# A change to a kernel

A Trainium2 kernel in raw Bass. Each change is traced through the code before it is run; then its result is given, and at the end why.

## The inputs

From the reference program:

~~~python
kernel_name = 'mk_seq_postln_d1_jaxref_r8_f21b35'
~~~

The reference program's inputs, by name, type and shape:

~~~text
L0_attn_x: float32 [8, 512, 128]
L0_attn_Wq: float32 [128, 128]
L0_attn_bq: float32 [128]
L0_attn_Wk: float32 [128, 128]
L0_attn_bk: float32 [128]
L0_attn_Wv: float32 [128, 128]
L0_attn_bv: float32 [128]
L0_attn_Wo: float32 [128, 128]
L0_attn_bo: float32 [128]
L0_ffn_wf: float32 [128, 128]
L0_ffn_uf: float32 [128, 128]
L0_ffn_bf: float32 [128]
L0_ffn_wi: float32 [128, 128]
L0_ffn_ui: float32 [128, 128]
L0_ffn_bi: float32 [128]
L0_ffn_wc: float32 [128, 128]
L0_ffn_uc: float32 [128, 128]
L0_ffn_bc: float32 [128]
L0_ffn_wo: float32 [128, 128]
L0_ffn_uo: float32 [128, 128]
L0_ffn_bo: float32 [128]
L0_ffn_in_c: float32 [128]
~~~

## The kernel

This version passes the check below.

~~~python
from contextlib import ExitStack
import concourse.bass as bass
from concourse import mybir
ALU = mybir.AluOpType
ACT = mybir.ActivationFunctionType
F32 = mybir.dt.float32
F32R = mybir.dt.float32r
T = 8
N = 512
D = 128
C = N // D
DZ = D + 1
H_TILES = 4
DVE_AHEAD, POOL_AHEAD, ACT_AHEAD = 2, 3, 5
WC = 2
DVE_NORM = [1,1,1,1,1,1,1,3]
LN_EPS = 1e-5
Z_EPS = 1e-6
WK_T, WQ_T = range(2)
WV, WO_T = range(2)
GATES = 3
BQ, BF, BI, BC, C0, BV = range(6)
COLS = 6
BK_ROW, BOUT_ROW = range(2)
HIGH, LOW, ONE = 0, 32, 64
WARM_UP = 8
def build(nc, x, xt, w_kq, w_vo_in, w_gate, w_out, rows, att_row, out):
    with ExitStack() as ctx:
        def sb(name, shape, dt=F32):
            return ctx.enter_context(nc.sbuf_tensor(name, shape, dt))
        def bank(name):
            return ctx.enter_context(nc.psum_tensor(name, [D, N], F32))
        def sem(name):
            return ctx.enter_context(nc.semaphore(name))
        x_rows = sb("x_rows", [D, T, C, D])
        x_cols = sb("x_cols", [D, T, C, D])
        wkq = sb("wkq", [D, 2 * D + COLS])
        wvo_in = sb("wvo_in", [D, 2, D])
        wgate = sb("wgate", [D, 2 * GATES, D])
        wout = sb("wout", [D, 2, D])
        col = wkq[:, 2 * D:]
        row = sb("row", [LOW + 1, 2, D])
        batt = sb("batt", [D, D])
        ident = sb("ident", [D, D])
        ones_r = sb("ones_r", [D, D], F32R)
        minus_half = sb("minus_half", [D, C])
        minus_one = sb("minus_one", [D, 1])
        half_b = sb("half_b", [D, 2])
        s0 = sb("s0", [D, 1])
        first_b = sb("first_b", [D, GATES])
        wgate_hi = sb("wgate_hi", [D, 2 * GATES, D], F32R)
        wgate_lo = sb("wgate_lo", [D, 2 * GATES, D], F32R)
        uo_half = sb("uo_half", [D, D])
        bv_wide = sb("bv_wide", [D, D])
        w_vo = sb("w_vo", [D, D])
        bias_z = sb("bias_z", [D, DZ])
        eps_z = sb("eps_z", [D, DZ])
        row_hi = sb("row_hi", [LOW + 1, 2, D], F32R)
        row_parts = sb("row_parts", [D, 2, D], F32R)
        table = sb("table", [D, 1])
        k_exp = sb("k_exp", [D, 2, C, D])
        k_rows = sb("k_rows", [D, 2, C, D])
        q_exp = sb("q_exp", [D, 2, N])
        q_relu = sb("q_relu", [D, 2, N])
        q_cols = sb("q_cols", [D, 2, C, D])
        k_pair = sb("k_pair", [D, 2, D])
        k_sum = sb("k_sum", [D, 2, D])
        xk = sb("xk", [D, 2, D])
        kvo = sb("kvo", [D, 2, DZ])
        z_inv = sb("z_inv", [D, 2, C])
        x1 = sb("x1", [D, T, C, D])
        stats = sb("stats", [D, 2 * T, C, 6])
        mean_var = sb("mean_var", [D, 2 * T, C, 2])
        var_eps = sb("var_eps", [D, 2 * T, C])
        rstd = sb("rstd", [D, 2 * T, C])
        shift = sb("shift", [D, T, C])
        x1_cols = sb("x1_cols", [D, T, C, D])
        x1_hi = sb("x1_hi", [D, 2, N], F32R)
        x1_lo = sb("x1_lo", [D, 2, N], F32R)
        th_f = sb("th_f", [D, N])
        th_i = sb("th_i", [D, N])
        th_c = sb("th_c", [D, N])
        keep = sb("keep", [D, N])
        new = sb("new", [D, N])
        s = sb("s", [D, 2, C, D])
        s_hi = sb("s_hi", [D, 2, N], F32R)
        s_lo = sb("s_lo", [D, 2, N], F32R)
        h_rows = sb("h_rows", [D, H_TILES, C, D])
        ps_k, ps_q = bank("ps_k"), bank("ps_q")
        ps_f, ps_i, ps_c = bank("ps_f"), bank("ps_i"), bank("ps_c")
        ps_x1 = bank("ps_x1")
        ps_ctx = ctx.enter_context(nc.psum_tensor("ps_ctx", [D, 2, N], F32))
        ctx_view = ps_ctx[:, :, 0:2 * DZ].rearrange("p b (c d) -> p b c d", d=DZ)
        small = ps_ctx[:, 1, 2 * DZ:3 * DZ]
        out_banks = [ps_k[:], ps_q[:], ps_ctx[:, 0, :], ps_ctx[:, 1, :], ps_x1[:], ps_f[:], ps_i[:], ps_c[:]]
        kq_in, vo_in, gate_in, out_in = sem("kq_in"), sem("vo_in"), sem("gate_in"), sem("out_in")
        row_in, batt_in = sem("row_in"), sem("batt_in")
        x_rows_in = [sem(f"x_rows_in{t}") for t in range(T)]
        x_cols_in = [sem(f"x_cols_in{t}") for t in range(T)]
        ident_ok, ones_ok, minus_one_ok, pool_c = sem("ident_ok"), sem("ones_ok"), sem("minus_one_ok"), sem("pool_c")
        vecs_ok, rows_ok, eps_z_ok, dve_c = sem("vecs_ok"), sem("rows_ok"), sem("eps_z_ok"), sem("dve_c")
        split_hi, split_lo = sem("split_hi"), sem("split_lo")
        setup_mm, bias_z_ok, w_vo_ok, first_b_ok = sem("setup_mm"), sem("bias_z_ok"), sem("w_vo_ok"), sem("first_b_ok")
        k_mm, k_exp_ok, k_ok = sem("k_mm"), sem("k_exp_ok"), sem("k_ok")
        q_mm, q_exp_ok, q_relu_ok, q_ok = sem("q_mm"), sem("q_exp_ok"), sem("q_relu_ok"), sem("q_ok")
        k_pair_ok, k_sum_ok, xk_mm, xk_ok = sem("k_pair_ok"), sem("k_sum_ok"), sem("xk_mm"), sem("xk_ok")
        kvo_mm, kvo_ok = sem("kvo_mm"), sem("kvo_ok")
        ctx_mm, z_ok, y_ok = sem("ctx_mm"), sem("z_ok"), sem("y_ok")
        y_small_ok = sem("y_small_ok")
        st_ok, agg_ok, var_ok, rstd_ok, x1_ok = sem("st_ok"), sem("agg_ok"), sem("var_ok"), sem("rstd_ok"), sem("x1_ok")
        shift_ok = sem("shift_ok")
        x1t_mm, x1c_ok, x1hi_ok, x1lo_ok = sem("x1t_mm"), sem("x1c_ok"), sem("x1hi_ok"), sem("x1lo_ok")
        f_mm, i_mm, c_mm = sem("f_mm"), sem("i_mm"), sem("c_mm")
        f_ok, i_ok, c_ok = sem("f_ok"), sem("i_ok"), sem("c_ok")
        keep_ok, new_ok, s_ok, shi_ok, slo_ok = sem("keep_ok"), sem("new_ok"), sem("s_ok"), sem("shi_ok"), sem("slo_ok")
        out_mm, h_ok, w_ok, y2_ok, stored = sem("out_mm"), sem("h_ok"), sem("w_ok"), sem("y2_ok"), sem("stored")
        y2_act_ok, wp_ok = sem("y2_act_ok"), sem("wp_ok")
        block = ctx.enter_context(nc.Block())
        def rows_of(dram, t):
            return dram[t].rearrange("(p c) d -> p c d", c=C)
        def periods():
            def inside(v):
                return v if 0 <= v < T else None
            for n in range(T + 2):
                yield inside(n + 1), inside(n), inside(n - 1), inside(n - 2)
        @block.sync
        def _(sp):
            sp.dma_start(x_cols[:, 0], xt[0]).then_inc(x_cols_in[0], 16)
            sp.dma_start(row[:], rows.partition_broadcast(LOW + 1)).then_inc(row_in, 16)
            sp.dma_start(wvo_in[:], w_vo_in).then_inc(vo_in, 16)
            sp.dma_start(x_rows[:, 0], rows_of(x, 0)).then_inc(x_rows_in[0], 16)
            sp.dma_start(batt[:], att_row.partition_broadcast(D)).then_inc(batt_in, 16)
            sp.dma_start(wgate[:], w_gate).then_inc(gate_in, 16)
            for t in range(1, T):
                sp.dma_start(x_cols[:, t], xt[t]).then_inc(x_cols_in[t], 16)
                sp.dma_start(x_rows[:, t], rows_of(x, t)).then_inc(x_rows_in[t], 16)
                if t == 1:
                    sp.dma_start(wout[:], w_out).then_inc(out_in, 16)
            for t in range(T):
                sp.wait_ge(y2_ok, sum(DVE_NORM[:t + 1]))
                sp.wait_ge(y2_act_ok, t + 1)
                sp.dma_start(rows_of(out, t), x1[:, t]).then_inc(stored, 16)
            sp.wait_ge(stored, 16 * T)
        @block.gpsimd
        def _(pool):
            nc.gpsimd.memset(minus_one[:], -1.0).then_inc(minus_one_ok, 1)
            nc.gpsimd.memset(ident[:], 0.0).then_inc(pool_c, 1)
            nc.gpsimd.memset(minus_half[:], -0.5).then_inc(pool_c, 1)
            pool.wait_ge(pool_c, 2)
            nc.gpsimd.affine_select(out=ident[:], in_=ident[:], compare_op=ALU.not_equal, fill=1.0, base=0,
                                    pattern=[[-1, D]], channel_multiplier=1).then_inc(ident_ok, 1)
            def key_sums(a):
                pool.wait_ge(k_ok, a + 1)
                if a >= 1:
                    pool.wait_ge(k_sum_ok, a)
                nc.gpsimd.tensor_tensor(k_pair[:], k_rows[:, a % 2, 0:2], k_rows[:, a % 2, 2:4], ALU.add).then_inc(k_pair_ok, 1)
                pool.wait_ge(k_pair_ok, a + 1)
                if a >= 2:
                    pool.wait_ge(kvo_mm, a - 1)
                nc.gpsimd.tensor_tensor(k_sum[:, a % 2], k_pair[:, 0], k_pair[:, 1], ALU.add).then_inc(k_sum_ok, 1)
            def reciprocal_root(n):
                pool.wait_ge(var_ok, n + 1)
                nc.gpsimd.tensor_tensor(rstd[:, n], var_eps[:, n], minus_half[:], ALU.pow).then_inc(rstd_ok, 1)
            def second_residual(t):
                pool.wait_ge(h_ok, t + 1)
                nc.gpsimd.tensor_tensor(x1[:, t, WC:], x1[:, t, WC:], h_rows[:, t % H_TILES, WC:], ALU.add).then_inc(wp_ok, 1)
            key_sums(0)
            for k, a, b, t in periods():
                if t is not None and t >= 1:
                    pool.wait_ge(shi_ok, t)
                    nc.gpsimd.tensor_tensor(s_lo[:, (t - 1) % 2], s[:, (t - 1) % 2].rearrange("p c d -> p (c d)"),
                                            s_hi[:, (t - 1) % 2].bitcast(F32), ALU.subtract).then_inc(slo_ok, 1)
                if b is not None:
                    reciprocal_root(b)
                if k is not None:
                    key_sums(k)
            for t in range(POOL_AHEAD):
                second_residual(t)
            for t in range(T):
                reciprocal_root(T + t)
                if t + POOL_AHEAD < T:
                    second_residual(t + POOL_AHEAD)
        @block.tensor
        def _(pe):
            def warm_up():
                pe.wait_ge(ones_ok, 1)
                for _ in range(WARM_UP):
                    nc.tensor.matmul(ps_f[:], ones_r[:], ones_r[:].unsqueeze(1).to_broadcast([D, C, D]),
                                     start=True, stop=True)
            def keys(a):
                if a == 0:
                    pe.wait_ge(kq_in, 16)
                pe.wait_ge(x_cols_in[a], 16)
                if a >= 1:
                    pe.wait_ge(k_exp_ok, a)
                    pe.wait_ge(k_ok, a)
                for c in range(C):
                    nc.tensor.matmul(ps_k[:, c * D:(c + 1) * D], x_cols[:, a, c], wkq[:, WK_T * D:(WK_T + 1) * D],
                                     start=(c == 0), stop=False, skip_group_check=True)
                if a == 0:
                    pe.wait_ge(rows_ok, 1)
                nc.tensor.matmul(ps_k[:], ones_r[:], row_parts[:, BK_ROW].unsqueeze(1).to_broadcast([D, C, D]),
                                 start=False, stop=True, skip_group_check=True).then_inc(k_mm, 1)
            def queries(a):
                if a >= 1:
                    pe.wait_ge(q_relu_ok, a)
                nc.tensor.matmul(ps_q[:], wkq[:, WQ_T * D:(WQ_T + 1) * D], x_cols[:, a].rearrange("p c d -> p (c d)"),
                                 start=True, stop=True).then_inc(q_mm, 1)
            def keys_x(a):
                pe.wait_ge(x_rows_in[a], 16)
                pe.wait_ge(k_ok, a + 1)
                if a >= 1:
                    pe.wait_ge(y_small_ok, a)
                for c in range(C):
                    mm = nc.tensor.matmul(small[:, 0:D], x_rows[:, a, c], k_rows[:, a % 2, c],
                                          start=(c == 0), stop=(c == C - 1))
                mm.then_inc(xk_mm, 1)
            def key_values(a):
                if a == 0:
                    pe.wait_ge(bias_z_ok, 1)
                    pe.wait_ge(w_vo_ok, 1)
                pe.wait_ge(k_sum_ok, a + 1)
                pe.wait_ge(xk_ok, a + 1)
                nc.tensor.matmul(small[:], k_sum[:, a % 2], bias_z[:], start=True, stop=False, skip_group_check=True)
                nc.tensor.matmul(small[:, 0:D], xk[:, a % 2], w_vo[:], start=False, stop=True,
                                 skip_group_check=True).then_inc(kvo_mm, 1)
            def context(b):
                pe.wait_ge(q_ok, b + 1)
                pe.wait_ge(kvo_ok, b + 1)
                if b >= 1:
                    pe.wait_ge(y_ok, b)
                for c in range(C):
                    mm = nc.tensor.matmul(ctx_view[:, c // 2, c % 2], q_cols[:, b % 2, c], kvo[:, b % 2],
                                          start=True, stop=True, skip_group_check=True)
                mm.then_inc(ctx_mm, 1)
            def x1_turned(b):
                if b == 0:
                    pe.wait_ge(ident_ok, 1)
                pe.wait_ge(x1_ok, b + 1)
                if b >= 1:
                    pe.wait_ge(x1c_ok, b)
                for c in range(C):
                    mm = nc.tensor.transpose(ps_x1[:, c * D:(c + 1) * D], x1[:, b, c], ident[:])
                mm.then_inc(x1t_mm, 1)
            gates = [(ps_f, f_ok, f_mm), (ps_i, i_ok, i_mm), (ps_c, c_ok, c_mm)]
            def gate_x_high(g, t):
                ps, used, _ = gates[g]
                if t == 0:
                    pe.wait_ge(split_lo, 1)
                if t >= 1:
                    pe.wait_ge(used, t)
                pe.wait_ge(x1hi_ok, t + 1)
                nc.tensor.matmul(ps[:], wgate_hi[:, g], x1_hi[:, t % 2], start=True, stop=False)
                nc.tensor.matmul(ps[:], wgate_lo[:, g], x1_hi[:, t % 2], start=False, stop=False)
            def gate_x_low(g, t):
                ps, _, done = gates[g]
                pe.wait_ge(x1lo_ok, t + 1)
                mm = nc.tensor.matmul(ps[:], wgate_hi[:, g], x1_lo[:, t % 2], start=False, stop=(t == 0))
                if t == 0:
                    mm.then_inc(done, 1)
            def gate_s_high(g, t):
                ps, u, last = gates[g][0], GATES + g, (t - 1) % 2
                pe.wait_ge(shi_ok, t)
                nc.tensor.matmul(ps[:], wgate_hi[:, u], s_hi[:, last], start=False, stop=False)
                nc.tensor.matmul(ps[:], wgate_lo[:, u], s_hi[:, last], start=False, stop=False)
            def gate_s_low(g, t):
                ps, _, done = gates[g]
                pe.wait_ge(slo_ok, t)
                nc.tensor.matmul(ps[:], wgate_hi[:, GATES + g], s_lo[:, (t - 1) % 2], start=False, stop=True).then_inc(done, 1)
            def gate_s(g, t):
                if t >= 1:
                    gate_s_high(g, t)
                    gate_s_low(g, t)
            def out_x(t):
                ps = out_banks[t]
                if t == 0:
                    pe.wait_ge(out_in, 16)
                    pe.wait_ge(k_ok, T)
                if t < 3:
                    pe.wait_ge(x1c_ok, t + 1)
                if t == 1:
                    pe.wait_ge(q_relu_ok, T)
                if t == 2:
                    pe.wait_ge(y_ok, T)
                    pe.wait_ge(y_small_ok, T)
                if t == 4:
                    pe.wait_ge(x1c_ok, T)
                if t >= T - GATES:
                    pe.wait_ge([f_ok, i_ok, c_ok][t - (T - GATES)], T)
                for c in range(C):
                    nc.tensor.matmul(ps[:, c * D:(c + 1) * D], x1_cols[:, t, c], wout[:, 0],
                                     start=(c == 0), stop=False, skip_group_check=True)
                nc.tensor.matmul(ps, ones_r[:], row_parts[:, BOUT_ROW].unsqueeze(1).to_broadcast([D, C, D]),
                                 start=False, stop=False, skip_group_check=True)
            def out_s(t):
                if t == 0:
                    pe.wait_ge(s_ok, T)
                for c in range(C):
                    mm = nc.tensor.matmul(out_banks[t][:, c * D:(c + 1) * D], s[:, (T - 1) % 2, c], uo_half[:],
                                          start=False, stop=(c == C - 1), skip_group_check=True)
                mm.then_inc(out_mm, 1)
            def setup_attention():
                pe.wait_ge(vo_in, 16)
                nc.tensor.matmul(ps_i[:, 0:D], wvo_in[:, WV], wvo_in[:, WO_T], start=True, stop=True,
                                 skip_group_check=True).then_inc(setup_mm, 1)
                pe.wait_ge(vecs_ok, 1)
                nc.tensor.matmul(ps_x1[:, 0:D], bv_wide[:], wvo_in[:, WO_T], start=True, stop=True,
                                 skip_group_check=True).then_inc(setup_mm, 1)
            def setup_gates():
                pe.wait_ge(gate_in, 16)
                for g in range(GATES):
                    mm = nc.tensor.matmul(ps_c[:, g:g + 1], wgate[:, GATES + g], col[:, C0:C0 + 1],
                                          start=True, stop=True, skip_group_check=True)
                mm.then_inc(setup_mm, 1)
            warm_up()
            keys(0)
            queries(0)
            setup_attention()
            for k, a, b, t in periods():
                if a == 0:
                    keys_x(a)
                    keys(k)
                    key_values(a)
                    context(a)
                    queries(k)
                    continue
                if k is not None:
                    keys(k)
                    if a == 1:
                        keys_x(a)
                    queries(k)
                if a == T - 1:
                    out_x(0)
                if t == T - 2:
                    out_x(1)
                if t == T - 1:
                    out_x(3)
                    for g in range(GATES):
                        gate_x_high(g, t)
                        gate_s_high(g, t)
                        gate_x_low(g, t)
                        if g == 0:
                            continue
                        if g == 1:
                            gate_s_low(0, t)
                        gate_s_low(g, t)
                    continue
                if t is not None:
                    for g in range(GATES):
                        gate_x_high(g, t)
                        gate_x_low(g, t)
                if a is not None and a > 1:
                    keys_x(a)
                if t == T - 2:
                    gate_s_high(0, t)
                    gate_s_high(1, t)
                    gate_s_low(0, t)
                    gate_s_low(1, t)
                elif t is not None:
                    gate_s(0, t)
                if a is not None:
                    key_values(a)
                    if a == 1:
                        setup_gates()
                if t is not None:
                    if t < T - 2:
                        gate_s(1, t)
                    gate_s(2, t)
                if a is not None:
                    context(a)
                if t == T - 2:
                    out_x(2)
                if b is not None:
                    x1_turned(b)
            out_x(4)
            for t in range(T):
                if t >= 5:
                    out_x(t)
                out_s(t)
        @block.scalar
        def _(act):
            act.dma_start(wkq[:], w_kq).then_inc(kq_in, 16)
            act.wait_ge(minus_one_ok, 1)
            nc.scalar.activation(table[:], minus_one[:], ACT.Exp)
            def key_exp(a):
                act.wait_ge(k_mm, a + 1)
                nc.scalar.activation(k_exp[:, a % 2].rearrange("p c d -> p (c d)"), ps_k[:], ACT.Exp,
                                     bias=minus_one[:, 0:1]).then_inc(k_exp_ok, 1)
            def query_exp(a):
                act.wait_ge(q_mm, a + 1)
                nc.scalar.activation(q_exp[:, a % 2], ps_q[:], ACT.Exp, bias=col[:, BQ:BQ + 1]).then_inc(q_exp_ok, 1)
                nc.scalar.activation(q_relu[:, a % 2], ps_q[:], ACT.Relu, bias=col[:, BQ:BQ + 1]).then_inc(q_relu_ok, 1)
            def tanh(ps, done, t, made, out_tile, scale, bias, ok):
                act.wait_ge(done, t + 1)
                if t >= 1:
                    act.wait_ge(made, t)
                nc.scalar.activation(out_tile[:], ps[:], ACT.Tanh, bias=bias, scale=scale).then_inc(ok, 1)
            def normalise(t):
                act.wait_ge(shift_ok, t + 1)
                for c in range(DVE_NORM[t], C):
                    ins = nc.scalar.activation(x1[:, t, c], x1[:, t, c], ACT.Identity, bias=shift[:, t, c:c + 1],
                                               scale=rstd[:, T + t, c:c + 1])
                ins.then_inc(y2_act_ok, 1)
            def xk_copy(a):
                act.wait_ge(xk_mm, a + 1)
                nc.scalar.activation(xk[:, a % 2], small[:, 0:D], ACT.Copy).then_inc(xk_ok, 1)
            def x1_high(b):
                act.wait_ge(x1t_mm, b + 1)
                nc.scalar.activation(x1_hi[:, b % 2], ps_x1[:], ACT.Copy).then_inc(x1hi_ok, 1)
            def x1_whole(b):
                act.wait_ge(x1lo_ok, b + 1)
                nc.scalar.activation(x1_cols[:, b].rearrange("p c d -> p (c d)"), ps_x1[:],
                                     ACT.Copy).then_inc(x1c_ok, 1)
            act.wait_ge(kq_in, 16)
            key_exp(0)
            query_exp(0)
            act.wait_ge(setup_mm, 1)
            nc.scalar.activation(w_vo[:], ps_i[:, 0:D], ACT.Copy).then_inc(w_vo_ok, 1)
            for k, a, b, t in periods():
                if a == 0:
                    xk_copy(a)
                if k is not None:
                    key_exp(k)
                if a == 1:
                    xk_copy(a)
                if t is not None and t >= 1:
                    act.wait_ge(s_ok, t)
                    nc.scalar.activation(s_hi[:, (t - 1) % 2], s[:, (t - 1) % 2].rearrange("p c d -> p (c d)"),
                                         ACT.Copy).then_inc(shi_ok, 1)
                if t is not None:
                    x1_whole(t)
                if k is not None:
                    query_exp(k)
                if a == 0:
                    act.wait_ge(gate_in, 16)
                    nc.scalar.activation(wgate_hi[:, 0:GATES], wgate[:, 0:GATES], ACT.Copy)
                    nc.scalar.activation(wgate_hi[:, GATES:2 * GATES], wgate[:, GATES:2 * GATES], ACT.Copy,
                                         scale=0.5).then_inc(split_hi, 1)
                if a is not None and a > 1:
                    xk_copy(a)
                if t is not None:
                    tanh(ps_f, f_mm, t, keep_ok, th_f, 0.5, half_b[:, 0:1] if t else first_b[:, 0:1], f_ok)
                    tanh(ps_i, i_mm, t, new_ok, th_i, 0.5, half_b[:, 1:2] if t else first_b[:, 1:2], i_ok)
                    tanh(ps_c, c_mm, t, new_ok, th_c, 1.0, col[:, BC:BC + 1] if t else first_b[:, 2:3], c_ok)
                if b is not None:
                    x1_high(b)
            for t in range(T + ACT_AHEAD):
                if t < T:
                    act.wait_ge(out_mm, t + 1)
                    if t >= H_TILES:
                        act.wait_ge(w_ok, t - H_TILES + 1)
                        act.wait_ge(wp_ok, t - H_TILES + 1)
                    nc.scalar.activation(h_rows[:, t % H_TILES].rearrange("p c d -> p (c d)"), out_banks[t],
                                         ACT.Tanh).then_inc(h_ok, 1)
                if t >= ACT_AHEAD:
                    normalise(t - ACT_AHEAD)
        @block.vector
        def _(dve):
            def setup():
                nc.vector.memset(ones_r[:].bitcast(F32), 1.0).then_inc(ones_ok, 1)
                nc.vector.memset(row_parts[:].bitcast(F32), 0.0).then_inc(dve_c, 1)
                nc.vector.memset(bias_z[:], 1.0).then_inc(dve_c, 1)
                nc.vector.memset(eps_z[:], Z_EPS).then_inc(dve_c, 1)
                dve.wait_ge(dve_c, 3)
                nc.vector.memset(row_parts[ONE:ONE + 1, BK_ROW].bitcast(F32), 1.0).then_inc(dve_c, 1)
                dve.wait_ge(dve_c, 4)
                dve.wait_ge(row_in, 16)
                nc.vector.tensor_copy(row_hi[LOW:LOW + 1], row[LOW:LOW + 1]).then_inc(dve_c, 1)
                nc.vector.tensor_copy(row_parts[HIGH:HIGH + 1], row[HIGH:HIGH + 1]).then_inc(dve_c, 1)
                dve.wait_ge(dve_c, 6)
                nc.vector.tensor_tensor(row_parts[LOW:LOW + 1], row[LOW:LOW + 1], row_hi[LOW:LOW + 1].bitcast(F32),
                                        ALU.subtract).then_inc(rows_ok, 1)
                dve.wait_ge(kq_in, 16)
                dve.wait_ge(ones_ok, 1)
                nc.vector.tensor_scalar(bv_wide[:], ones_r[:].bitcast(F32), col[:, BV:BV + 1], None,
                                        ALU.mult).then_inc(vecs_ok, 1)
                nc.vector.tensor_scalar(half_b[:], col[:, BF:BI + 1], 0.5, None, ALU.mult).then_inc(dve_c, 1)
                nc.vector.tensor_scalar(s0[:], col[:, C0:C0 + 1], 2.0, None, ALU.mult).then_inc(dve_c, 1)
                dve.wait_ge(batt_in, 16)
                nc.vector.tensor_scalar(eps_z[:, 0:D], batt[:], Z_EPS, None, ALU.mult).then_inc(eps_z_ok, 1)
            def setup_products():
                dve.wait_ge(setup_mm, 2)
                nc.vector.tensor_tensor(bias_z[:, 0:D], ps_x1[:, 0:D], batt[:], ALU.add).then_inc(bias_z_ok, 1)
            def first_biases():
                dve.wait_ge(setup_mm, 3)
                nc.vector.tensor_tensor(first_b[:], ps_c[:, 0:GATES], col[:, BF:BC + 1], ALU.add).then_inc(first_b_ok, 1)
                dve.wait_ge(first_b_ok, 1)
                nc.vector.tensor_scalar(first_b[:, 0:2], first_b[:, 0:2], 0.5, None, ALU.mult).then_inc(first_b_ok, 1)
            def split_low():
                dve.wait_ge(split_hi, 1)
                nc.vector.tensor_tensor(wgate_lo[:, 0:GATES], wgate[:, 0:GATES], wgate_hi[:, 0:GATES].bitcast(F32),
                                        ALU.subtract)
                g = slice(GATES, 2 * GATES)
                nc.vector.scalar_tensor_tensor(
                    wgate_lo[:, g].rearrange("p g d -> p (g d)"), wgate[:, g].rearrange("p g d -> p (g d)"), 0.5,
                    wgate_hi[:, g].rearrange("p g d -> p (g d)").bitcast(F32), ALU.mult, ALU.subtract).then_inc(split_lo, 1)
                dve.wait_ge(out_in, 16)
                nc.vector.tensor_scalar(uo_half[:], wout[:, 1], 0.5, None, ALU.mult).then_inc(dve_c, 1)
            def statistics(n, tile):
                for c in range(C):
                    st = nc.vector.bn_stats(stats[:, n, c], tile[:, c])
                st.then_inc(st_ok, 1)
            def moments(n):
                dve.wait_ge(st_ok, n + 1)
                for c in range(C):
                    ag = nc.vector.bn_aggr(mean_var[:, n, c], stats[:, n, c])
                ag.then_inc(agg_ok, 1)
            def variance(n):
                dve.wait_ge(agg_ok, n + 1)
                nc.vector.tensor_scalar(var_eps[:, n], mean_var[:, n, :, 1], LN_EPS, None, ALU.add).then_inc(var_ok, 1)
            def normalise(n, tile, done, chunks):
                dve.wait_ge(rstd_ok, n + 1)
                for c in range(chunks):
                    ins = nc.vector.tensor_scalar(tile[:, c], tile[:, c], mean_var[:, n, c, 0:1], rstd[:, n, c:c + 1],
                                                  ALU.subtract, ALU.mult)
                ins.then_inc(done, 1)
            def reciprocal_z(b):
                dve.wait_ge(ctx_mm, b + 1)
                nc.vector.reciprocal(z_inv[:, b % 2].rearrange("p (b c) -> p b c", c=2),
                                     ctx_view[:, :, :, D]).then_inc(z_ok, 1)
            def residual(b, chunks, done):
                dve.wait_ge(z_ok, b + 1)
                for c in chunks:
                    ins = nc.vector.scalar_tensor_tensor(x1[:, b, c], ctx_view[:, c // 2, c % 2, 0:D],
                                                         z_inv[:, b % 2, c:c + 1], x_rows[:, b, c, 0:D], ALU.mult, ALU.add)
                ins.then_inc(done, 1)
            def x1_low(b):
                dve.wait_ge(x1hi_ok, b + 1)
                nc.vector.tensor_tensor(x1_lo[:, b % 2], ps_x1[:], x1_hi[:, b % 2].bitcast(F32),
                                        ALU.subtract).then_inc(x1lo_ok, 1)
            def key_max(a):
                dve.wait_ge(k_exp_ok, a + 1)
                nc.vector.scalar_tensor_tensor(k_rows[:, a % 2], k_exp[:, a % 2], 1.0,
                                               ps_k[:].rearrange("p (c d) -> p c d", d=D), ALU.min,
                                               ALU.max).then_inc(k_ok, 1)
            def query_sum(a):
                dve.wait_ge(q_exp_ok, a + 1)
                dve.wait_ge(q_relu_ok, a + 1)
                nc.vector.scalar_tensor_tensor(q_cols[:, a % 2].rearrange("p c d -> p (c d)"), q_exp[:, a % 2], 1.0,
                                               q_relu[:, a % 2], ALU.min, ALU.add).then_inc(q_ok, 1)
            def key_values(a):
                if a == 0:
                    dve.wait_ge(eps_z_ok, 1)
                dve.wait_ge(kvo_mm, a + 1)
                nc.vector.tensor_tensor(kvo[:, a % 2], small[:], eps_z[:], ALU.add).then_inc(kvo_ok, 1)
            setup()
            key_max(0)
            setup_products()
            query_sum(0)
            for k, a, b, t in periods():
                if a == 0:
                    key_values(a)
                    key_max(k)
                    continue
                if b is not None:
                    reciprocal_z(b)
                    residual(b, range(C // 2, C), y_small_ok)
                    residual(b, range(C // 2), y_ok)
                    dve.wait_ge(y_ok, b + 1)
                    dve.wait_ge(y_small_ok, b + 1)
                    statistics(b, x1[:, b])
                    moments(b)
                    variance(b)
                if a == 1:
                    query_sum(a)
                if k is not None:
                    key_max(k)
                    if a > 1:
                        query_sum(k)
                if a is not None:
                    key_values(a)
                if b is not None:
                    normalise(b, x1[:, b], x1_ok, C)
                if a == 1:
                    split_low()
                    first_biases()
                    query_sum(k)
                if t is not None:
                    dve.wait_ge(f_ok, t + 1)
                    if t == 0:
                        nc.vector.tensor_scalar(keep[:], th_f[:], 1.0, s0[:, 0:1], ALU.add, ALU.mult).then_inc(keep_ok, 1)
                    else:
                        nc.vector.scalar_tensor_tensor(keep[:], th_f[:], 1.0, s[:, (t - 1) % 2].rearrange("p c d -> p (c d)"),
                                                       ALU.add, ALU.mult).then_inc(keep_ok, 1)
                    dve.wait_ge(i_ok, t + 1)
                    dve.wait_ge(c_ok, t + 1)
                    nc.vector.scalar_tensor_tensor(new[:], th_i[:], 1.0, th_c[:], ALU.add, ALU.mult).then_inc(new_ok, 1)
                    dve.wait_ge(keep_ok, t + 1)
                    dve.wait_ge(new_ok, t + 1)
                    nc.vector.scalar_tensor_tensor(s[:, t % 2].rearrange("p c d -> p (c d)"), keep[:], 0.5, new[:],
                                                   ALU.mult, ALU.add).then_inc(s_ok, 1)
                if b is not None:
                    x1_low(b)
            def second_residual(t):
                dve.wait_ge(h_ok, t + 1)
                nc.vector.tensor_tensor(x1[:, t, 0:WC], x1[:, t, 0:WC], h_rows[:, t % H_TILES, 0:WC], ALU.add).then_inc(w_ok, 1)
            def second_normalise(t):
                dve.wait_ge(rstd_ok, T + t + 1)
                nc.vector.scalar_tensor_tensor(shift[:, t], mean_var[:, T + t, :, 0], -1.0, rstd[:, T + t],
                                               ALU.mult, ALU.mult).then_inc(shift_ok, 1)
                for c in range(DVE_NORM[t]):
                    nc.vector.tensor_scalar(x1[:, t, c], x1[:, t, c], mean_var[:, T + t, c, 0:1], rstd[:, T + t, c:c + 1],
                                            ALU.subtract, ALU.mult).then_inc(y2_ok, 1)
            for t in range(DVE_AHEAD):
                second_residual(t)
            for t in range(T):
                dve.wait_ge(w_ok, t + 1)
                dve.wait_ge(wp_ok, t + 1)
                statistics(T + t, x1[:, t])
                if t + DVE_AHEAD < T:
                    second_residual(t + DVE_AHEAD)
                moments(T + t)
                if 1 <= t < T - 1:
                    second_normalise(t - 1)
                variance(T + t)
            second_normalise(T - 2)
            second_normalise(T - 1)
def kernel(**inputs):
    import numpy as np
    import concourse.bacc as bacc
    from concourse.bass_utils import run_bass_kernel_spmd
    i = {name.removeprefix("L0_"): np.asarray(a) for name, a in inputs.items()}
    x = np.ascontiguousarray(i["attn_x"])
    xt = np.ascontiguousarray(x.reshape(T, D, C, D).transpose(0, 3, 2, 1))
    def packed(*mats):
        return np.ascontiguousarray(np.stack(mats, axis=1))
    cols = packed(i["attn_bq"], i["ffn_bf"], i["ffn_bi"], i["ffn_bc"], i["ffn_in_c"], i["attn_bv"])
    arrays = {
        "x": x,
        "xt": xt,
        "w_kq": np.ascontiguousarray(np.concatenate([i["attn_Wk"].T, i["attn_Wq"].T, cols], axis=1)),
        "w_vo_in": packed(i["attn_Wv"], i["attn_Wo"].T),
        "w_gate": packed(*(i["ffn_" + n].T for n in ("wf", "wi", "wc", "uf", "ui", "uc"))),
        "w_out": packed(i["ffn_wo"].T, i["ffn_uo"].T),
        "rows": np.ascontiguousarray(np.stack([i["attn_bk"], i["ffn_bo"]])),
        "att_row": i["attn_bo"],
    }
    nc = bacc.Bacc("TRN2", target_bir_lowering=False, num_devices=1)
    aps = [nc.dram_tensor(n, a.shape, F32, kind="ExternalInput").ap() for n, a in arrays.items()]
    out = nc.dram_tensor("out", (T, N, D), F32, kind="ExternalOutput").ap()
    build(nc, *aps, out)
    return run_bass_kernel_spmd(nc, [arrays], core_ids=[0]).results[0]["out"]
~~~

## The check

Each version is built for the chip and then run in the instruction-level simulator with its race detector on. The run must end, and the outputs must be finite and agree with the reference within bounds. A version can fail by a data race, a semaphore race, a deadlock, NaN or inf, wrong values, a read of memory that it has not written, or a refusal by the build. The simulator fills memory that was never written with NaN and refuses most reads of bytes that still belong to an earlier tile.

## Change 1, to the kernel above

~~~diff
--- before.py
+++ after.py
@@ -13,7 +13,7 @@
 H_TILES = 4
 DVE_AHEAD, POOL_AHEAD, ACT_AHEAD = 2, 3, 5
 WC = 2
-DVE_NORM = [1,1,1,1,1,1,1,3]
+DVE_NORM = [0, 1, 1, 0, 1, 0, 1, 3]
 LN_EPS = 1e-5
 Z_EPS = 1e-6
 WK_T, WQ_T = range(2)
@@ -335,16 +335,6 @@
                     out_x(1)
                 if t == T - 1:
                     out_x(3)
-                    for g in range(GATES):
-                        gate_x_high(g, t)
-                        gate_s_high(g, t)
-                        gate_x_low(g, t)
-                        if g == 0:
-                            continue
-                        if g == 1:
-                            gate_s_low(0, t)
-                        gate_s_low(g, t)
-                    continue
                 if t is not None:
                     for g in range(GATES):
                         gate_x_high(g, t)
~~~

### Trace

1. Hunks.
 - `DVE_NORM` goes from `[1,1,1,1,1,1,1,3]` to `[0, 1, 1, 0, 1, 0, 1, 3]`. It touches the `y2_ok` counts, the `x1` chunks normalised by vector and by scalar, and the store wait.
 - In the tensor queue, under `if t == T - 1:`, the gate loop and its `continue` go; only `out_x(3)` stays. This touches `ps_f`, `ps_i`, `ps_c` and `f_mm`, `i_mm`, `c_mm` at t = 7.

2. `DVE_NORM`, store waits. `sp.wait_ge(y2_ok, sum(DVE_NORM[:t + 1]))` now waits 0, 1, 2, 2, 3, 3, 4, 7. The increments sit inside `for c in range(DVE_NORM[t])`, one per chunk, so vector makes 7 in all. The last count matches. With a zero entry the vector loop is empty, and no `ins` is used after it. A wait for 0 holds at once, and tile 0 is then guarded by `sp.wait_ge(y2_act_ok, t + 1)`, whose increment hangs on scalar's last chunk. That closes the store side.

3. `DVE_NORM`, new scalar accesses. For t = 0, 3, 5 scalar runs `range(0, 4)` and now rewrites chunk 0 of `x1[:, t]`. Could this overtake vector's residual write or the `bn_stats` read of chunk 0? Scalar waits `shift_ok` at t + 1. Vector issues that instruction after `dve.wait_ge(rstd_ok, T + t + 1)`, which follows `var_ok`, which follows `agg_ok`, which follows `st_ok`. Before the statistics stand `dve.wait_ge(w_ok, t + 1)` and `dve.wait_ge(wp_ok, t + 1)`. Both the writes and the reads are finished by then. The operands `shift[:, t, 0:1]` and `rstd[:, T + t, 0:1]` are written over all C columns, so column 0 is there. Closed.

4. Removed block: when was it live? `periods()` yields (n+1, n, n-1, n-2) for n = 0..9. t = 7 occurs only at n = 9, where k, a and b are all None. The removed lines issued high, low and state products for all three gates, with each `gate_s_low` incrementing its gate's `done`. The waits that went with it are `used`, `x1hi_ok`, `x1lo_ok`, `shi_ok` and `slo_ok`. The same helpers in the general path carry them, wherever those helpers are still called.

5. General path at t = 7, by hand.
 - `out_x(3)` runs.
 - The loop runs `gate_x_high(g, 7)` and `gate_x_low(g, 7)` for g = 0, 1, 2. In the latter `stop=(t == 0)` is False, and `if t == 0: mm.then_inc(done, 1)` gives no increment.
 - `if t == T - 2` is false, as 7 is not 6. `elif t is not None: gate_s(0, t)` runs, and `f_mm` reaches 8.
 - Under the next `if t is not None:`, `if t < T - 2: gate_s(1, t)` asks 7 < 6, which is false. `gate_s(2, t)` runs, and `c_mm` reaches 8.
 Is gate 1's state product issued anywhere else at t = 7? The only other calls are `gate_s_high(1, t)` and `gate_s_low(1, t)` under `t == T - 2`, which is the previous period. It is not issued.

6. Count of `i_mm`: t = 0 gives one from `gate_x_low`; t = 1..5 give five from `gate_s(1, t)`; t = 6 gives one from the special branch. The total is 7. Scalar at t = 7 runs `tanh(ps_i, i_mm, t, new_ok, ...)`, which begins `act.wait_ge(done, t + 1)`, so it waits for 8. No later instruction increments `i_mm`.

7. Does execution reach that wait? Scalar at n = 9 waits `s_ok` 7, makes `s_hi`, then runs `x1_whole(7)`, for which `x1_low(7)` was issued at n = 8. The `ps_f` tanh then passes with `f_mm` = 8 and `keep_ok` = 7. Pool makes `slo_ok` 7 from `shi_ok` 7, so tensor's gate 0 and gate 2 complete. Tensor's `used` waits at 7 are met by the t = 6 tanhs. Nothing blocks earlier.

8. Consequences. Scalar stops at `i_mm` >= 8. Vector computes `keep` and stops at `dve.wait_ge(i_ok, t + 1)`. `s_ok` stays at 7, so tensor, after `out_x(4)`, stops in `out_s(0)` at `pe.wait_ge(s_ok, T)`. Pool waits on `h_ok` and sync on `y2_act_ok`. The unfinished group in `ps_i` is never read, so no wrong value or NaN comes from it first.

9. Weighing. The constant change is ordered by `shift_ok` and counts correctly. The removed block leaves gate 1 without its state product at the last step, on every schedule. The forecast is a hang at scalar's wait for `i_mm` >= 8, with all the other queues stuck behind it.

Verdict before the run: it deadlocks (chance of passing: 2 in 100).

### Result

The version deadlocked.

~~~text
DeadlockException: Deadlock detected!
simulate(): machine quiescent with 52 timeline(s) still parked — deadlock:
  core 0 I-1010: parked on SemWait { wait: SyncWait { sync_type: semaphore, id: 164, ant_name: Some("i_mm"), wait_mode: sem_ge_imm, wait_value: Some(8), wait_reg: None }, receive_overhead_ns: 4 }
  core 0 I-1444: parked on SemWait { wait: SyncWait { sync_type: semaphore, id: 167, ant_name: Some("i_ok"), wait_mode: sem_ge_imm, wait_value: Some(8), wait_reg: None }, receive_overhead_ns: 11 }
  core 0 I-183: parked on SemWait { wait: SyncWait { sync_type: semaphore, id: 175, ant_name: Some("h_ok"), wait_mode: sem_ge_imm, wait_value: Some(1), wait_reg: None }, receive_overhead_ns: 35 }
  core 0 I-75: parked on SemWait { wait: SyncWait { sync_type: semaphore, id: 179, ant_name: Some("y2_act_ok"), wait_mode: sem_ge_imm, wait_value: Some(1), wait_reg: None }, receive_overhead_ns: 0 }
[cut]
~~~

## Trying a fix

Step 6 found it: I-1010 is scalar's wait for `i_mm` >= 8, which gate 1 leaves at 7. I-1444 on `i_ok` 8 and the waits on `h_ok` 1 and `y2_act_ok` 1 follow as in step 8; the rest of the message is cut.

~~~diff
--- before.py
+++ after.py
@@ -354,5 +354,5 @@
                         setup_gates()
                 if t is not None:
-                    if t < T - 2:
+                    if t != T - 2:
                         gate_s(1, t)
                     gate_s(2, t)
~~~

At t = 7 `gate_s(1, t)` now adds gate 1's state products and brings `i_mm` to 8; t = 6 keeps its special branch, so nothing is counted twice. The `shi_ok` and `slo_ok` waits at 7 are already met for gate 0. The deadlock hid the tail, where `DVE_NORM` brings a store wait for 0 on `y2_ok`; the detector's view of it is the main risk. Its data is guarded by `y2_act_ok`, so a pass is likely. Chance of passing: 91 in 100.

The patched version passed the check.

The pass confirms that the eighth `i_mm` increment releases scalar and that the tail completes; the patched version was not run on a chip. The patch cures the fault, since gate 1's missing state products are computed as well as counted. Both hunks of the change stay. The new `DVE_NORM` passed only together with the patch, wait for 0 included. The code shows no other place to mend.

## Why change 1 failed

The deciding rule, that a wait needs as many increments as it names, comes from the code and the message. In the passing kernel the guard `if t < T - 2:` was harmless at t = 7: the removed block issued gate 1's state products itself and skipped the guard by `continue`. A chip would likely hang too: the Trainium skill's page on debugging hangs lists unsatisfiable semaphore waits as a cause. Not run.

The trace in hindsight. The forecast was right. Step 5 decided it by running gate 1 through the general path at t = 7, and step 6 turned that into a count; the runs bear both out. The message also confirms step 8 for vector and sync. The failing run issued none of the stores of step 2 and none of the scalar normalisation of step 3. The patched version keeps that constant and passes, which supports both steps in the simulator.

To carry over. When a special-case block that ends in `continue` is removed, run the general path for that trip and check that each guard written around the block still lets through all the work the block did, and every increment the waiters count on.
